# A change to a kernel

A Trainium2 kernel in raw Bass. Each change is traced through the code before it is run; then its result is given, and at the end why.

## The inputs

From the reference program:

~~~python
kernel_name = 'mk_adj_preln_d2_adj_r2_13f6dd'
~~~

The reference program's inputs, by name, type and shape:

~~~text
x: float32 [2048, 512]
adj: float32 [2048, 2048]
L0_gnn_adj_scaling_factor: float32 []
L0_gnn_weight: float32 [512, 512]
L0_gnn_wgt_alpha: float32 []
L0_gnn_act_alpha: float32 []
L0_gnn_act_alpha2: float32 []
~~~

## The kernel

This version passes the check below. Parts that the changes do not touch are left out, as marked.

~~~python
import numpy as np
import concourse.bass as bass
from concourse import mybir
from contextlib import ExitStack
P = 128
N = 2048
D = 512
T = N // P
KD = D // P
W = N // 2
B = W // P
UNITS = 2 * T
PAIR = 2 * N
DH = D // 2
RING = 4
AHEAD = 20
ACT_LEVELS = 2 ** 4 - 1
WGT_LEVELS = 2 ** 3 - 1
SA = 256.0
SG = 256.0
SZ = 32.0
GROUPS = (0, 2, 4, 8, 12, T)
LATE_GROUPS = (0, 13, T)
LATE_SUMS = (0, 2)
EVEN = (10, 12, 14, 18, 20, 22, 26)
SUMMED = EVEN
MOVED = tuple(sorted(tuple(range(3, 30, 2)) + EVEN))
ADDED = tuple(range(1, 30, 2))
TURNED = tuple(u for u in range(UNITS) if u not in MOVED)
EPS = 1e-5
def gnn_kernel(nc, x, adj, adj_scale, weight, wgt_alpha, act_alpha, act_alpha2, out):
    f32, f16, i16 = mybir.dt.float32, mybir.dt.float16, mybir.dt.int16
    ALU, ACT, AXIS = mybir.AluOpType, mybir.ActivationFunctionType, mybir.AxisListType
    ds = bass.ds
    ctx = ExitStack()
    with ctx:
        def sb(name, cols, dt=f32):
            return ctx.enter_context(nc.sbuf_tensor(name, [P, cols], dt))
        def pb(name, cols, dt=f32):
            return ctx.enter_context(nc.psum_tensor(name, [P, cols], dt))
        def sem(name):
            return ctx.enter_context(nc.semaphore(name))
        at = sb("at", T * PAIR, f16)
        feat = sb("feat", T * D)
        featp = feat[:, :].bitcast(f16)
        small = sb("small", T * D, f16)
        a_in = sb("a_in", 4 * W)
        zp = a_in[:, :].bitcast(f16)
        split = sb("split", 2 * 2 * W, f16)
        splitf = split[:, :].bitcast(f32)
        tmp = sb("tmp", 2 * D)
        ident = sb("ident", P, f16)
        ident32 = sb("ident32", P)
        mean_of = sb("mean_of", P)
        scal_row = sb("scal_row", 4)
        scal = sb("scal", 4)
        rec = sb("rec", 4)
        cst = sb("cst", 8)
        k_act, c_sup, c_out, k_wgt = cst[:, 0:1], cst[:, 1:2], cst[:, 2:3], cst[:, 3:4]
        b_wgt = cst[:, 4:5]
        st = sb("st", 8 * 6)
        mv = sb("mv", T * 2)
        mv3 = mv[:, :].rearrange("p (t two) -> p t two", two=2)
        pause = sb("pause", 1)
        var = sb("var", 2 * T)
        inv = sb("inv", 2 * T)
        c_wgt = inv[:, 0:1]
        nt1 = sb("nt1", 2 * T)
        nt2 = sb("nt2", 2 * T)
        rowsum = sb("rowsum", UNITS)
        mask = sb("mask", T)
        rd = sb("rd", T)
        shift = sb("shift", T)
        cz = sb("cz", T)
        wstat = sb("wstat", 4)
        colp = sb("colp", UNITS * B)
        late_shift = sb("late_shift", T)
        cols = sb("cols", T)
        def late(tile, off, cols, dt):
            v = at[:, tile * PAIR + off:tile * PAIR + off + cols * (2 if dt == f32 else 1)]
            return v.bitcast(f32) if dt == f32 else v
        w_raw = late(14, 0, KD * D, f32)
        w_num = late(13, 0, KD * D, f16)
        w_int = late(13, 2048, KD * D, f16)
        acc = late(15, 0, W, f32)
        def stage_no(u):
            return (MOVED.index(u) - len(MOVED)) % 3
        def stage(u, lo):
            k = stage_no(u)
            return late(14 + k // 2, 2048 * (k % 2 if k < 2 else 1) + lo * W, W, f16)
        xq = [late(12, 1024 * k, 2 * D, f16) for k in range(2)]
# ... lines 92 to 98 left out
        BANK = [ps_a[:, 0:D], ps_a[:, D:2 * D], ps_b[:, 0:D], ps_b[:, D:2 * D], ps_h[:, :], ps_m[:, :],
                ps_p[:, 0:D], ps_p[:, D:2 * D]]
        def turn_no(u):
            if u == "acc":
                return turn_no(28) + 1
            return TURNED.index(u) + (u > 28)
        def turn_bank(u):
            k = turn_no(u)
            return ps_p if k == 0 else ps_b if k % 2 and k > 1 else ps_a
        def turn_before(u):
            k = turn_no(u)
            return k - 1 if k > 3 else 0
        hT_ps_bank = [ps_h[:, :].bitcast(f16), ps_m[:, :].bitcast(f16)]
        def sup_banks(m):
            return ps_a if m and m % 2 == 0 else ps_b
        def l0_bank(r):
            if r >= 14:
                return (ps_h, ps_m)[r - 14][:, :]
            return ps_p[:, (r % 2) * D:(r % 2 + 1) * D]
# ... lines 118 to 149 left out
        turned = sem("turned")
        rs_done = sem("rs_done")
        athi = sem("athi")
        zeroed = sem("zeroed")
        acc_done = sem("acc_done")
        hi_ready = sem("hi_ready")
        lo_ready = sem("lo_ready")
        at_moved = [[sem(f"at_moved{k}{lo}") for lo in range(2)] for k in range(3)]
        atlo = sem("atlo")
        prod_done = sem("prod_done")
# ... lines 160 to 167 left out
        half_used = sem("half_used")
        z_ps = sem("z_ps")
        zhi = sem("zhi")
        z_ready = sem("z_ready")
        y_done = sem("y_done")
        y_out = sem("y_out")
        block = ctx.enter_context(nc.Block())
        x_tiles = x.rearrange("(t p) d -> p t d", p=P)
        out_tiles = out.rearrange("(t p) d -> p t d", p=P)
        feat3 = feat[:, :].rearrange("p (t d) -> p t d", d=D)
        at4 = at[:, :].rearrange("p (r two i) -> p r two i", two=2, i=N)
        def in_tile(u):
            return (6, 7, 8, 9, 12, 11, 10, 13)[(u - RING) // 2]
        def waited_in(u):
            first = 2 * (4, 5, 6, 7, 10, 9, 8, 11)[u // 2 - 6] - 4
            return first, first + 1
        def unit_in(u):
            if RING <= u < AHEAD:
                return late(in_tile(u), u % 2 * 2 * W, W, f32)
            return a_in[:, (u % RING) * W:(u % RING + 1) * W]
        def before(u):
            return u - AHEAD if u < AHEAD + RING else u - RING
        def sum_in(v):
            if v == 0:
                return splitf[:, W:2 * W]
            if v == 1:
                return tmp[:, :]
            k = (v - 2) % 4
            return a_in[:, k * W:(k + 1) * W]
        def sum_arrival(v):
            return s_pre[v] if v < 2 else s_arr[(v - 2) % 4]
        def sum_arrivals(v):
            return 16 if v < 2 else 16 * ((v - 2) // 4 + 1)
        def used(v):
            return v - v // T + 1
        def part(k, lo):
            return split[:, (2 * k + lo) * W:(2 * k + lo + 1) * W]
        def at_half(r, lo, h):
            return at[:, r * PAIR + lo * N + h * W:r * PAIR + lo * N + (h + 1) * W]
        def at_block(r, lo, j):
            return at[:, ds(r * PAIR + lo * N + j * P, P)]
        def at_across(h, lo, j):
            return at4[:, B * h:B * (h + 1), lo, j * P:(j + 1) * P]
        def g_part(t, lo):
            return featp[:, ds(t * 2 * D + lo * D, D)]
        def z_part(j, lo):
            if j < B:
                return small[:, (2 * j + lo) * D:(2 * j + lo + 1) * D]
            return zp[:, (2 * (j - B) + lo) * D:(2 * (j - B) + lo + 1) * D]
        def arr_sem(u):
            return a_arr[u] if u < AHEAD else a_arr[u % RING]
        TURNS = {r: [2 * r + 4] for r in range(2, 12)}
        TURNS.update({1: [4, 6], 12: [28, "acc"], 13: [30, 31]})
        for u in EVEN:
            TURNS[u // 2 - 2] = []
        ROW_SUMS = {2: [0], 4: [1, 2, 4], "acc": []}
        MOVES = {1: [9], 2: [10, 11], 3: [12], 4: [13, 14], 5: [15], 6: [17, 18], 7: [19, 20], 8: [21, 22],
                 9: [23, 25], 10: [26], 11: [27, 29]}
        ADD_AT = {u: (u - 7) // 2 for u in ADDED if u >= 9}
        FIRST, LAST = range(0, B // 2), range(B // 2, B)
        SUMS_OF = {5: [[(10, FIRST)], [], [(10, LAST)]], 7: [[(12, FIRST)], [(12, LAST)], []],
                   8: [[(14, FIRST)], [(14, LAST)], []], 9: [[(18, FIRST)], [(18, LAST)], []],
                   10: [[], [], [(20, FIRST)]], 11: [[], [(20, LAST)], [(22, FIRST)]],
                   12: [[], [], [(22, LAST), (26, FIRST)]], 13: [[], [], [(26, LAST)]]}
        PARTS = sum(len(place) for places in SUMS_OF.values() for place in places)
        def wait_moved(engine, u):
            k = MOVED.index(u)
            same = [w for w in MOVED[:k + 1] if stage_no(w) == stage_no(u)]
            for lo in range(2):
                engine.wait_ge(at_moved[stage_no(u)][lo], 16 * len(same))
        def arrivals(u):
            return 16 if u < AHEAD else 16 * ((u - AHEAD) // RING + 2)
        @block.sync
        def _(sp):
            def load_x(n):
                sp.dma_start(feat3[:, 2 * n:2 * n + 2, :], x_tiles[:, 2 * n:2 * n + 2, :]).then_inc(x_in[n], 16)
            def rows(u):
                sp.dma_start(unit_in(u), adj[(u // 2) * P:(u // 2 + 1) * P, (u % 2) * W:(u % 2 + 1) * W])\
                  .then_inc(arr_sem(u), 16)
            def rows_again(u):
                free_slot(before(u))
                rows(u)
            def free_slot(u):
                if u in ADDED:
                    sp.wait_ge(acc_done, ADDED.index(u) + 1)
                if u in MOVED:
                    sp.wait_ge(lo_ready, MOVED.index(u) + 1)
                else:
                    sp.wait_ge(turned, turn_no(u) + 1)
                    sp.wait_ge(rs_done, TURNED.index(u) + 1)
            def move(u):
                for lo, ready in ((0, hi_ready), (1, lo_ready)):
                    sp.wait_ge(ready, MOVED.index(u) + 1)
                    if u == 29:
                        wait_moved(sp, MOVED[-3])
                        wait_moved(sp, MOVED[-2])
                    elif u >= 12:
                        free_slot(waited_in(u)[lo])
                    sp.dma_start_transpose(at_half(u // 2, lo, u % 2).rearrange("p (b i) -> p b i", i=P), stage(u, lo))\
                      .then_inc(at_moved[stage_no(u)][lo], 16)
            def store_x1(t):
                sp.wait_ge(x1_ready, t + 1)
                sp.dma_start(out_tiles[:, t:t + 1, :], feat3[:, t:t + 1, :]).then_inc(x1_stored[t], 16)
            def sums(v):
                h, j = v // T, v % T
                sp.dma_start(sum_in(v), adj[j * P:(j + 1) * P, h * W:(h + 1) * W]).then_inc(sum_arrival(v), 16)
            for h in range(2):
                sp.dma_start(w_raw[:, 2 * h * D:2 * (h + 1) * D].rearrange("p (k d) -> p k d", d=D),
                             weight.rearrange("(k p) d -> p k d", p=P)[:, 2 * h:2 * h + 2, :]).then_inc(w_in[h], 16)
            for n in range(2):
                load_x(n)
            rows(0)
            rows(1)
            for n in range(2, T // 2):
                load_x(n)
            for u in range(2, 12):
                rows(u)
            sums(0)
            sums(1)
            sp.wait_ge(hT_ps, T // 2)
            rows(12)
            rows(13)
            move(3)
            move(5)
            sp.wait_ge(sq_ready, T // 2)
            rows(14)
            rows(15)
            move(7)
            LOADS = {9: [16], 10: [17], 11: [18], 12: [19], 13: [20], 14: [21], 15: [22], 17: [23], 20: [24], 21: [25], 22: [26],
                     23: [27], 25: [29, 28], 26: [30], 27: [31]}
            for r in range(1, 12):
                for u in MOVES[r]:
                    move(u)
                    for w in LOADS.get(u, []):
                        if w < AHEAD:
                            rows(w)
                        else:
                            rows_again(w)
            for v in range(2, 6):
                free_slot(UNITS - 6 + v)
                sums(v)
            for t in range(13):
                store_x1(t)
            for v in range(6, UNITS):
                if v in (6, 7, 8):
                    store_x1(v + 7)
                sp.wait_ge(slo, v - 3)
                sums(v)
            sp.wait_ge(z_ps, 2 * B)
            for k in range(4):
                for t in range(4 * k, 4 * k + 4):
                    sp.wait_ge(x1_stored[t], 16)
                sp.dma_start(feat3[:, 4 * k:4 * k + 4, :], out_tiles[:, 4 * k:4 * k + 4, :]).then_inc(x1_back[k], 16)
            for t in range(T - 1):
                sp.wait_ge(y_out, t + 1)
                sp.dma_start(out_tiles[:, t:t + 1, :], feat3[:, t:t + 1, :]).then_inc(out_stored, 16)
            for h in range(2):
                sp.wait_ge(y_out, T + h)
                sp.dma_start(out_tiles[:, T - 1:T, h * DH:(h + 1) * DH], feat3[:, T - 1:T, h * DH:(h + 1) * DH])\
                  .then_inc(out_stored, 16)
            sp.wait_ge(out_stored, 16 * (T + 1))
        @block.gpsimd
        def _(pool):
# ... lines 331 to 349 left out
            def link(ins):
                ins.then_inc(pool_chain, 1)
                links[0] += 1
                pool.wait_ge(pool_chain, links[0])
            for n in range(1, len(GROUPS) - 1):
                a, b = GROUPS[n], GROUPS[n + 1]
                c = slice(a + 1, b + 1)
# ... lines 357 to 361 left out
                link(nc.gpsimd.tensor_scalar(nt2[:, c], nt2[:, c], -0.25, 0.75, ALU.mult, ALU.add))
                link(nc.gpsimd.tensor_tensor(inv[:, c], inv[:, c], nt2[:, c], ALU.mult))
                nc.gpsimd.tensor_tensor(shift[:, a:b], shift[:, a:b], inv[:, c], ALU.mult).then_inc(shift_ready, 1)
            for k, u in enumerate(ADDED):
                pool.wait_ge(arr_sem(u), arrivals(u))
                if u in ADD_AT:
                    pool.wait_ge(prod_done, ADD_AT[u])
                if k == 0:
                    pool.wait_ge(lo_ready, 3)
                    nc.gpsimd.tensor_scalar(acc, unit_in(u), 0.0, 1.0, ALU.add, ALU.mult).then_inc(acc_done, 1)
                else:
                    pool.wait_ge(acc_done, k)
                    nc.gpsimd.tensor_tensor(acc, acc, unit_in(u), ALU.add).then_inc(acc_done, 1)
        @block.scalar
        def _(act):
            act.wait_ge(consts, 1)
            for n, v in ((2, act_alpha), (1, wgt_alpha), (3, act_alpha2), (0, adj_scale)):
                act.dma_start(scal_row[0:1, n:n + 1], v.partition_broadcast(1)).then_inc(scal_in, 16)
            def root(n, a, b):
                act.wait_ge(var_ready, n)
                nc.scalar.activation(nt1[:, a:b], var[:, a:b], ACT.Sqrt).then_inc(sd_ready, 1)
            def group_root(g):
                root(g + 1, GROUPS[g] + (g > 0), GROUPS[g + 1] + 1)
            def late_sqrt(g):
                root(len(GROUPS) + g, 0 if g == 0 else T + LATE_GROUPS[g], T + LATE_GROUPS[g + 1])
            def row_sum(u):
                act.wait_ge(arr_sem(u), arrivals(u))
                act.wait_ge(turned, turn_no(u) + 1)
                if u in ADDED:
                    act.wait_ge(acc_done, ADDED.index(u) + 1)
                nc.scalar.activation(unit_in(u), unit_in(u), ACT.Copy, accum_out=rowsum[:, u:u + 1]).then_inc(rs_done, 1)
            parts = [0]
            def sum_blocks(u, blocks):
                wait_moved(act, u)
                both = at4[:, u // 2, :, (u % 2) * W:(u % 2 + 1) * W].rearrange("p two (b i) -> p b two i", i=P)
                if parts[0]:
                    act.wait_ge(blocks_summed, parts[0])
                for n, b in enumerate(blocks):
                    unread = (ps_h, ps_m)[n // 2][:, n % 2 * 2 * P:(n % 2 + 1) * 2 * P]
                    last = nc.scalar.activation(unread.rearrange("p (two i) -> p two i", i=P), both[:, b, :, :],
                                                ACT.Copy, scale=1.0 / SA,
                                                accum_out=colp[:, u * B + b:u * B + b + 1])
                last.then_inc(blocks_summed, 1)
                parts[0] += 1
            def hi_rows(u):
                k = MOVED.index(u)
                act.wait_ge(arr_sem(u), arrivals(u))
                if k < 3:
                    act.wait_ge(w_ready, 2)
                else:
                    wait_moved(act, MOVED[k - 3])
                nc.scalar.activation(stage(u, 0), unit_in(u), ACT.Copy, scale=SA, accum_out=rowsum[:, u:u + 1])\
                  .then_inc(hi_ready, 1)
            def hi_turned(u):
                act.wait_ge(turned, turn_no(u) + 1)
                if 12 <= u < 28:
                    first = waited_in(u)[0]
                    if first in MOVED:
                        act.wait_ge(lo_ready, MOVED.index(first) + 1)
                    else:
                        act.wait_ge(rs_done, TURNED.index(first) + 1)
                nc.scalar.activation(at_half(u // 2, 0, u % 2), turn_bank(u)[:, :], ACT.Copy, scale=SA)\
                  .then_inc(athi, 1)
            def turn_hi(u):
                if u == 28:
                    wait_moved(act, MOVED[-3])
                    wait_moved(act, MOVED[-2])
                elif u == 30:
                    wait_moved(act, 29)
                if u != "acc":
                    hi_turned(u)
            def sum_rows(u):
                for w in ROW_SUMS.get(u, [u]):
                    row_sum(w)
            def normalise(n):
                if 2 * n in GROUPS:
                    act.wait_ge(shift_ready, GROUPS.index(2 * n) + 1)
                if n >= 2:
                    act.wait_ge(hT_ps, n - 1)
                for t in (2 * n, 2 * n + 1):
                    last = nc.scalar.activation(xq[n % 2][:, (t % 2) * D:(t % 2 + 1) * D].bitcast(i16),
                                                feat[:, t * D:(t + 1) * D],
                                                ACT.Relu, bias=shift[:, t:t + 1], scale=inv[:, t + 1:t + 2])
                last.then_inc(xn_ready, 1)
            def scale_weights_hi():
                act.wait_ge(c_wgt_ready, 1)
                nc.scalar.activation(w_num[:, 2 * D:4 * D].bitcast(i16), w_raw[:, 2 * D:4 * D], ACT.Identity,
                                     bias=b_wgt, scale=c_wgt).then_inc(w_scaled1, 1)
            def scale_support(m):
                act.wait_ge(sup_ps, m + 1)
                if m == 0:
                    act.wait_ge(factors_out, 2)
                if m >= 2:
                    act.wait_ge(sq_ready, m - 1)
                nc.scalar.activation(sq[m % 2].bitcast(i16), sup_banks(m)[:, :], ACT.Relu, scale=c_sup)\
                  .then_inc(sup_out, 1)
            def g_tile(t):
                act.wait_ge(late_ready, 1 + (t >= LATE_GROUPS[1]))
                if t >= 2:
                    act.wait_ge(g_ready, t - 1)
                else:
                    act.wait_ge(slo, 2)
                nc.scalar.activation(tmp[:, (t % 2) * D:(t % 2 + 1) * D], feat[:, t * D:(t + 1) * D], ACT.Relu,
                                     bias=late_shift[:, t:t + 1], scale=rd[:, t:t + 1]).then_inc(gt_ready, 1)
            def g_hi(t):
                act.wait_ge(x1_stored[t], 16)
                act.wait_ge(gt_ready, t + 1)
                nc.scalar.activation(g_part(t, 0), tmp[:, (t % 2) * D:(t % 2 + 1) * D], ACT.Copy).then_inc(ghi, 1)
            def sum_hi(v):
                act.wait_ge(sum_ready, v + 1)
                if v >= 2 and (v - 2) % T == T - 1:
                    act.wait_ge(z_ps, B * ((v - 2) // T + 1))
                elif v >= 2:
                    act.wait_ge(half_used, used(v - 2))
                nc.scalar.activation(part(v % 2, 0), sum_in(v), ACT.Copy).then_inc(shi, 1)
            def z_hi(t):
                act.wait_ge(z_ps, t + 1)
                nc.scalar.activation(z_part(t, 0), BANK[t % B], ACT.Copy, scale=cz[:, t:t + 1]).then_inc(zhi, 1)
            group_root(0)
            normalise(0)
            group_root(1)
            scale_weights_hi()
            hi_turned(0)
            group_root(2)
            normalise(1)
            hi_turned(1)
            normalise(2)
            scale_support(0)
            normalise(3)
            group_root(3)
            scale_support(1)
            scale_support(2)
            normalise(4)
            group_root(4)
            normalise(5)
            scale_support(3)
            normalise(6)
            normalise(7)
            scale_support(4)
            scale_support(5)
            hi_rows(3)
            scale_support(6)
            scale_support(7)
            hi_turned(2)
            hi_rows(5)
            hi_rows(7)
            for w in ROW_SUMS[2]:
                row_sum(w)
            act.wait_ge(zeroed, 1)
            act.wait_ge(hT_ready, T // 2)
            for r in range(1, 14):
                moves = MOVES.get(r, [])
                ahead, between, behind = SUMS_OF.get(r, [[], [], []])
                for u in TURNS[r][:1]:
                    turn_hi(u)
                for u, blocks in ahead:
                    sum_blocks(u, blocks)
                for u in moves[:1]:
                    hi_rows(u)
                for u in TURNS[r][:1]:
                    sum_rows(u)
                for u in TURNS[r][1:]:
                    turn_hi(u)
                    sum_rows(u)
                for u, blocks in between:
                    sum_blocks(u, blocks)
                for u in moves[1:]:
                    hi_rows(u)
                for u, blocks in behind:
                    sum_blocks(u, blocks)
                if r == 9:
                    sum_hi(0)
                if r == 11:
                    sum_hi(1)
            late_sqrt(0)
            g_tile(0)
            g_hi(0)
            g_tile(1)
            g_hi(1)
            late_sqrt(1)
            for v in range(2, T):
                g_tile(v)
                sum_hi(v)
                g_hi(v)
            sum_hi(T)
            for t in range(B - 1):
                z_hi(t)
            sum_hi(T + 1)
            z_hi(B - 1)
            for v in range(T + 2, UNITS):
                sum_hi(v)
            for t in range(B, T):
                z_hi(t)
        @block.vector
        def _(dve):
            count = [0]
            def link(ins, fill=None):
                ins.then_inc(chain, 1)
                count[0] += 1
                if fill:
                    fill()
                dve.wait_ge(chain, count[0])
            def rsqrt(n, s, fill=()):
                fill = list(fill) + [None] * (4 - len(fill))
                dve.wait_ge(sd_ready, n)
                link(nc.vector.reciprocal(s(inv), s(nt1)), fill[0])
                link(nc.vector.tensor_tensor(s(nt2), s(inv), s(inv), ALU.mult), fill[1])
                link(nc.vector.tensor_tensor(s(nt2), s(nt2), s(var), ALU.mult), fill[2])
                link(nc.vector.tensor_scalar(s(nt2), s(nt2), -0.5, 1.5, ALU.mult, ALU.add), fill[3])
            def stats(t):
                return st[:, 24 + 6 * (t % 4):30 + 6 * (t % 4)]
            seen = {}
            def bn(t):
                if t % 2 == 0:
                    dve.wait_ge(x_in[t // 2], 16)
                last = nc.vector.bn_stats(stats(t), feat[:, t * D:(t + 1) * D])
                if t % 2:
                    last.then_inc(chain, 1)
                    count[0] += 1
                    seen[t // 2] = count[0]
            def aggr(n):
                dve.wait_ge(chain, seen[n])
                for t in (2 * n, 2 * n + 1):
                    last = nc.vector.bn_aggr(mv[:, 2 * t:2 * t + 2], stats(t))
                link(last)
            def group_var(a, b):
                nc.vector.tensor_scalar(var[:, a + 1:b + 1], mv3[:, a:b, 1], EPS, k_act, ALU.add, ALU.mult).then_inc(var_ready, 1)
            def group_scale(n):
                a, b = GROUPS[n], GROUPS[n + 1]
                c = slice(a + (1 if a else 0), b + 1)
                dve.wait_ge(sd_ready, n + 1)
                link(nc.vector.reciprocal(inv[:, c], nt1[:, c]))
                link(nc.vector.tensor_tensor(nt2[:, c], inv[:, c], var[:, c], ALU.mult))
                link(nc.vector.tensor_tensor(nt2[:, c], nt2[:, c], nt1[:, c], ALU.add))
                link(nc.vector.reciprocal(inv[:, c], nt2[:, c]))
                nc.vector.scalar_tensor_tensor(shift[:, a:b], mv3[:, a:b, 0], -1.0, inv[:, a + 1:b + 1],
                                               ALU.mult, ALU.mult).then_inc(shift_ready, 1)
            def clamp_rows(m):
                dve.wait_ge(hT_ps, m + 1)
                if m >= 2:
                    dve.wait_ge(sup_ps, m - 1)
                nc.vector.tensor_scalar(hT[m % 2], hT_ps_bank[m % 2].bitcast(i16), float(ACT_LEVELS), None, ALU.min)\
                  .then_inc(hT_ready, 1)
            def clamp_support(m):
                dve.wait_ge(sup_out, m + 1)
                nc.vector.tensor_scalar(small[:, 2 * m * D:2 * (m + 1) * D], sq[m % 2].bitcast(i16), float(ACT_LEVELS),
                                        None, ALU.min).then_inc(sq_ready, 1)
            def clamp_weights(h):
                dve.wait_ge(w_scaled1 if h else w_scaled, 1)
                nc.vector.tensor_scalar(w_int[:, 2 * h * D:2 * (h + 1) * D],
                                        w_num[:, 2 * h * D:2 * (h + 1) * D].bitcast(i16),
                                        float(WGT_LEVELS), float(-WGT_LEVELS), ALU.min, ALU.max).then_inc(w_ready, 1)
            def column_sum(u):
                dve.wait_ge(athi, TURNED.index(u) + 1)
                nc.vector.tensor_reduce(colp[:, u * B:(u + 1) * B],
                                        turn_bank(u)[:, :].rearrange("p (b i) -> p b i", i=P), AXIS.X, ALU.add)
            def column_sum_late(u):
                both = at4[:, u // 2, :, (u % 2) * W:(u % 2 + 1) * W].rearrange("p two (b i) -> p b two i", i=P)
                return nc.vector.tensor_reduce(colp[:, u * B:(u + 1) * B], both, AXIS.XY, ALU.add)
            def lo_turned(u):
                dve.wait_ge(athi, TURNED.index(u) + 1)
                if 12 <= u < 28:
                    dve.wait_ge(acc_done, ADDED.index(waited_in(u)[1]) + 1)
                    dve.wait_ge(lo_ready, MOVED.index(waited_in(u)[1]) + 1)
                nc.vector.scalar_tensor_tensor(at_half(u // 2, 1, u % 2), turn_bank(u)[:, :], SA,
                                               at_half(u // 2, 0, u % 2), ALU.mult, ALU.subtract).then_inc(atlo, 1)
            def lo_rows(u):
                dve.wait_ge(hi_ready, MOVED.index(u) + 1)
                nc.vector.scalar_tensor_tensor(stage(u, 1), unit_in(u), SA, stage(u, 0), ALU.mult, ALU.subtract)\
                  .then_inc(lo_ready, 1)
            def scales():
                dve.wait_ge(scal_ps, 1)
                link(nc.vector.tensor_scalar(scal[:, :], ps_m[:, 2:6], float(P), None, ALU.mult))
                nc.vector.reciprocal(rec[:, :], scal[:, :])
                nc.vector.tensor_scalar(k_act, scal[:, 2:3], scal[:, 2:3], 0.25 / ACT_LEVELS ** 2, ALU.mult, ALU.mult)
                nc.vector.tensor_scalar(k_wgt, scal[:, 1:2], scal[:, 1:2], 0.25 / WGT_LEVELS ** 2, ALU.mult, ALU.mult)\
                  .then_inc(factors, 1)
            def weight_stats(k):
                if k % 2 == 0:
                    dve.wait_ge(w_in[k // 2], 16)
                last = nc.vector.bn_stats(st[:, 6 * k:6 * k + 6], w_raw[:, k * D:(k + 1) * D])
                if k == KD - 1:
                    last.then_inc(chain, 1)
                    count[0] += 1
                    seen["w"] = count[0]
            def weight_aggr():
                dve.wait_ge(chain, seen["w"])
                nc.vector.bn_aggr(wstat[:, 0:2], st[:, 0:6 * KD]).then_inc(wst_ready, 1)
            def weight_spread():
                dve.wait_ge(wst_ready, 1)
                dve.wait_ge(wst_ps, 1)
                link(nc.vector.tensor_tensor(wstat[:, 2:3], wstat[:, 0:1], ps_m[:, 0:1], ALU.subtract))
                nc.vector.scalar_tensor_tensor(wstat[:, 3:4], wstat[:, 2:3], wstat[:, 2:3], wstat[:, 1:2],
                                               ALU.mult, ALU.add).then_inc(wst_ready, 1)
            def weight_var():
                dve.wait_ge(factors, 1)
                dve.wait_ge(wst_ps, 2)
                nc.vector.tensor_scalar(var[:, 0:1], ps_m[:, 1:2], float(D * D) / float(D * D - 1), k_wgt,
                                        ALU.mult, ALU.mult)
            def weight_shift():
                nc.vector.tensor_scalar(b_wgt, ps_m[:, 0:1], c_wgt, -1.0, ALU.mult, ALU.mult).then_inc(c_wgt_ready, 1)
            def group_inverse(n):
                a, b = GROUPS[n], GROUPS[n + 1]
                dve.wait_ge(sd_ready, n + 1)
                nc.vector.reciprocal(inv[:, a + 1:b + 1], nt1[:, a + 1:b + 1]).then_inc(root_inverse, 1)
            weight_stats(0)
            weight_stats(1)
            weight_stats(2)
            scales()
            weight_stats(3)
            bn(0)
            weight_aggr()
            bn(1)
            weight_spread()
            aggr(0)
            bn(2)
            weight_var()
            group_var(GROUPS[0], GROUPS[1])
            bn(3)
            group_scale(0)
            aggr(1)
            weight_shift()
            group_var(GROUPS[1], GROUPS[2])
            bn(4)
            bn(5)
            bn(6)
            bn(7)
# ... lines 689 to 733 left out
            def x1_tile(r):
                dve.wait_ge(prod_done, r + 1)
                if r == 0:
                    dve.wait_ge(factors_out, 2)
                xr = feat[:, r * D:(r + 1) * D]
                nc.vector.scalar_tensor_tensor(xr, l0_bank(r), c_out, xr, ALU.mult, ALU.add).then_inc(x1_ready, 1)
                dve.wait_ge(x1_ready, r + 1)
                link(nc.vector.bn_stats(stats(r), xr))
                nc.vector.bn_aggr(mv[:, 2 * r:2 * r + 2], stats(r))
            def turned_out(u):
                if u == "acc":
                    dve.wait_ge(turned, turn_no(u) + 1)
                    nc.vector.tensor_reduce(colp[:, ADDED[1] * B:(ADDED[1] + 1) * B],
                                            turn_bank(u)[:, :].rearrange("p (b i) -> p b i", i=P), AXIS.X, ALU.add)\
                      .then_inc(atlo, 1)
                else:
                    column_sum(u)
                    lo_turned(u)
            dve.wait_ge(zeroed, 1)
            def late_var(g):
                a, b = LATE_GROUPS[g], LATE_GROUPS[g + 1]
                link(nc.vector.memset(pause[:, :], 0.0))
                nc.vector.tensor_scalar(var[:, T + a:T + b], mv3[:, a:b, 1], EPS, None, ALU.add).then_inc(var_ready, 1)
            def late_scale(g):
                a, b = LATE_GROUPS[g], LATE_GROUPS[g + 1]
                first = 0 if g == 0 else T + a
                rsqrt(len(GROUPS) + g, lambda t: t[:, first:T + b])
                link(nc.vector.tensor_tensor(inv[:, first:T + b], inv[:, first:T + b], nt2[:, first:T + b], ALU.mult))
                if g == 0:
                    link(nc.vector.tensor_tensor(inv[:, 0:T], inv[:, 0:T], mask[:, :], ALU.mult))
                    nc.vector.tensor_scalar(cz[:, :], inv[:, 0:T], 0.5 * SZ / (SA * SG), None, ALU.mult)
                link(nc.vector.scalar_tensor_tensor(rd[:, a:b], inv[:, T + a:T + b], SG, inv[:, a:b],
                                                    ALU.mult, ALU.mult))
                nc.vector.scalar_tensor_tensor(late_shift[:, a:b], mv3[:, a:b, 0], -1.0, rd[:, a:b],
                                               ALU.mult, ALU.mult).then_inc(late_ready, 1)
            def g_low(t):
                dve.wait_ge(ghi, t + 1)
                nc.vector.tensor_tensor(g_part(t, 1), tmp[:, (t % 2) * D:(t % 2 + 1) * D], g_part(t, 0),
                                        ALU.subtract).then_inc(g_ready, 1)
            def sum_unit(v):
                h, j = v // T, v % T
                u = sum_in(v)
                u3 = u.rearrange("p (t i) -> p t i", i=P)
                dve.wait_ge(sum_arrival(v), sum_arrivals(v))
                link(nc.vector.scalar_tensor_tensor(u3, u3, SA, at_across(h, 0, j), ALU.mult, ALU.add))
                last = nc.vector.tensor_tensor(u3, u3, at_across(h, 1, j), ALU.add)
                if j // B == h:
                    link(last)
                    diag = u[:, (j % B) * P:(j % B + 1) * P]
                    last = nc.vector.scalar_tensor_tensor(diag, ident[:, :], 2 * SA, diag, ALU.mult, ALU.add)
                last.then_inc(sum_ready, 1)
            def sum_lo(v):
                dve.wait_ge(shi, v + 1)
                nc.vector.tensor_tensor(part(v % 2, 1), sum_in(v), part(v % 2, 0), ALU.subtract).then_inc(slo, 1)
            def z_lo(t):
                dve.wait_ge(zhi, t + 1)
                nc.vector.scalar_tensor_tensor(z_part(t, 1), BANK[t % B], cz[:, t:t + 1], z_part(t, 0),
                                               ALU.mult, ALU.subtract).then_inc(z_ready, 1)
            for r in range(1, 14):
                now = TURNS[r]
                x1_tile(r - 1)
                for u in now[:1]:
                    turned_out(u)
                moves = MOVES.get(r, [])
                for u in moves[:1]:
                    lo_rows(u)
                for u in now[1:]:
                    turned_out(u)
                for u in moves[1:]:
                    lo_rows(u)
                if r - 3 in LATE_SUMS:
                    column_sum_late(r - 3)
                if r == 8:
                    sum_unit(0)
                if r == 9:
                    sum_lo(0)
                if r == 10:
                    sum_unit(1)
                if r == 11:
                    sum_lo(1)
            a, b = LATE_SUMS[0] * B, (LATE_SUMS[-1] + 1) * B
            link(nc.vector.memset(pause[:, :], 0.0))
            link(nc.vector.tensor_scalar(colp[:, a:b], colp[:, a:b], 1.0 / SA, None, ALU.mult))
            dve.wait_ge(blocks_summed, PARTS)
            nc.vector.tensor_reduce(cols[:, :], colp[:, :].rearrange("p (r t) -> p t r", t=T), AXIS.X, ALU.add)
            rs3 = rowsum[:, :].rearrange("p (t two) -> p t two", two=2)
            dve.wait_ge(rs_done, len(TURNED))
            dve.wait_ge(hi_ready, len(MOVED))
            for moved_sums in (rs3[:, ADDED[1] // 2:ADDED[-1] // 2 + 1, 1],
                               rs3[:, 5:14:2, 0], rs3[:, 6:11:4, 0]):
                last = nc.vector.tensor_scalar(moved_sums, moved_sums, 1.0 / SA, None, ALU.mult)
            link(last)
            link(nc.vector.tensor_tensor(nt2[:, 0:T], rs3[:, :, 0], rs3[:, :, 1], ALU.add))
            link(nc.vector.tensor_tensor(nt2[:, 0:T], nt2[:, 0:T], cols[:, :], ALU.add))
            link(nc.vector.tensor_scalar(nt2[:, 0:T], nt2[:, 0:T], 0.5, 1.0, ALU.mult, ALU.add))
            link(nc.vector.tensor_scalar(mask[:, :], nt2[:, 0:T], 0.0, None, ALU.is_gt))
            nc.vector.tensor_scalar(var[:, 0:T], nt2[:, 0:T], 1e-30, None, ALU.max)
            late_var(0)
            late_scale(0)
            x1_tile(13)
            g_low(0)
            sum_unit(2)
            g_low(1)
            x1_tile(14)
            sum_unit(3)
            x1_tile(15)
            late_var(1)
            late_scale(1)
            sum_lo(2)
            g_low(2)
            for v in range(3, T):
                if v + 1 < T:
                    sum_unit(v + 1)
                sum_lo(v)
                g_low(v)
            sum_unit(T)
            sum_unit(T + 1)
            sum_lo(T)
            for t in range(B - 1):
                z_lo(t)
            sum_lo(T + 1)
            z_lo(B - 1)
            sum_unit(T + 2)
            for v in range(T + 2, UNITS):
                if v + 1 < UNITS:
                    sum_unit(v + 1)
                sum_lo(v)
            for t in range(B, T):
                z_lo(t)
            def y_tile(n, out, products):
                dve.wait_ge(y_done, n + 1)
                nc.vector.scalar_tensor_tensor(out, products, 1.0 / (SA * SZ), out, ALU.mult, ALU.add).then_inc(y_out, 1)
            for t in range(T - 1):
                dve.wait_ge(x1_back[t // 4], 16)
                y_tile(t, feat[:, t * D:(t + 1) * D], BANK[t % 2])
            for h in range(2):
                y_tile(T - 1 + h, feat[:, (T - 1) * D + h * DH:(T - 1) * D + (h + 1) * DH], BANK[1 + h][:, 0:DH])
        @block.tensor
        def _(pe):
            pe.wait_ge(consts, 5)
            pe.wait_ge(scal_in, 64)
            nc.tensor.matmul(ps_m[:, 2:6], mean_of[:, :], scal_row[:, :], start=True, stop=True).then_inc(scal_ps, 1)
            for n, col in enumerate((0, 3)):
                pe.wait_ge(wst_ready, n + 1)
                nc.tensor.matmul(ps_m[:, n:n + 1], mean_of[:, :], wstat[:, col:col + 1], start=True, stop=True)\
                  .then_inc(wst_ps, 1)
            def keep_warm(products):
                for _ in range(products):
                    nc.tensor.matmul(ps_b[:, D:D + P], mean_of[:, :], mean_of[:, :], start=True, stop=True)
            def support(m):
                pe.wait_ge(hT_ready, m + 1)
                if m == 2:
                    pe.wait_ge(atlo, 2)
                elif m:
                    pe.wait_ge(sup_out, max(m - 1, 1))
                for t in range(2):
                    for k in range(KD):
                        last = nc.tensor.matmul(sup_banks(m)[:, t * D:(t + 1) * D],
                                                hT[m % 2][:, (t * KD + k) * P:(t * KD + k + 1) * P],
                                                w_int[:, k * D:(k + 1) * D], start=(k == 0), stop=(k == KD - 1))
                last.then_inc(sup_ps, 1)
            def transpose_rows(n):
                pe.wait_ge(xn_ready, n + 1)
                if n == 1:
                    pe.wait_ge(c_wgt_ready, 1)
                if n >= 2:
                    pe.wait_ge(hT_ready, n - 1)
                for k in range(2 * KD):
                    last = nc.tensor.transpose(hT_ps_bank[n % 2][:, k * P:(k + 1) * P], xq[n % 2][:, k * P:(k + 1) * P],
                                               ident[:, :])
                last.then_inc(hT_ps, 1)
            def turn(u):
                if u == "acc":
                    pe.wait_ge(acc_done, len(ADDED))
                else:
                    pe.wait_ge(arr_sem(u), arrivals(u))
# ... lines 910 to 918 left out
            def layer0(r, js):
                if js[0] == 0:
                    if 2 <= r < 14:
                        pe.wait_ge(x1_ready, r - 1)
                    if 2 * r in MOVED:
                        wait_moved(pe, 2 * r)
                    else:
                        pe.wait_ge(atlo, turn_no(2 * r) + 1 if r else 2)
                if js[0] <= B <= js[-1]:
                    if 2 * r + 1 in MOVED:
                        wait_moved(pe, 2 * r + 1)
                    else:
# ... lines 931 to 969 left out
            for r in range(1, 14):
# ... lines 971 to 973 left out
                layer0(r, list(range(0, 4)))
                if len(now) > 1:
                    turn(now[1])
                layer0(r, list(range(4, 10)))
                if len(now) > 2:
                    turn(now[2])
                layer0(r, list(range(10, T)))
# ... lines 981 to 983 left out
            def second(h, first, k, j, v):
# ... lines 985 to 987 left out
                for t in (0, 1, 2, 3, 6, 7, 4, 5) if first and h == 0 else range(B):
                    if first:
                        if h == 0:
                            if t == 0:
                                pe.wait_ge(atlo, len(TURNED) + 1)
                            if t >= 4:
                                pe.wait_ge(x1_ready, (15, 16, 13, 14)[t - 4])
# ... lines 995 to 1000 left out
            def second_last(h, k, j, v):
                pe.wait_ge(slo, v + 1)
                if h == 0:
                    pe.wait_ge(g_ready, j + 1)
                for t in range(B):
                    for lo, g_lo in ((0, 0), (0, 1), (1, 0)):
                        last = nc.tensor.matmul(BANK[t], part(k, lo)[:, t * P:(t + 1) * P], g_part(j, g_lo),
                                                start=False, stop=(lo == 1))
                    last.then_inc(z_ps, 1)
            def sweep(h):
                v = T * h
                second(h, True, 0, 0, v)
                second(h, False, 1, 1, v + 1)
                with pe.Fori(1, T // 2 - 1) as c:
                    for k in range(2):
                        second(h, False, k, 2 * c + k, v + 2 * c + k)
                second(h, False, 0, T - 2, v + T - 2)
                second_last(h, 1, T - 1, v + T - 1)
# ... lines 1019 to 1039 left out
            def third_half(h):
                pe.wait_ge(y_out, T - 2)
                for j in range(T):
                    for lo, z_lo in ((0, 0), (0, 1), (1, 0)):
                        last = nc.tensor.matmul(BANK[1 + h][:, 0:DH], at_block(T - 1, lo, j),
                                                z_part(j, z_lo)[:, h * DH:(h + 1) * DH],
                                                start=(j == 0 and lo + z_lo == 0), stop=(j == T - 1 and lo == 1))
                last.then_inc(y_done, 1)
            third_half(0)
            third_half(1)
_INS = ["x", "adj", "L0_gnn_adj_scaling_factor", "L0_gnn_weight", "L0_gnn_wgt_alpha", "L0_gnn_act_alpha",
        "L0_gnn_act_alpha2"]
def kernel(**inputs):
# ... lines 1053 to 1056 left out
    for name in _INS:
# ... lines 1058 to 1061 left out
        args.append(nc.dram_tensor(f"in_{name}", a.shape, mybir.dt.from_np(a.dtype), kind="ExternalInput").ap())
    args.append(nc.dram_tensor("out_0", (N, D), mybir.dt.float32, kind="ExternalOutput").ap())
# ... lines 1064 to 1067 left out
~~~

## The check

Each version is built for the chip and then run in the instruction-level simulator with its race detector on. The run must end, and the outputs must be finite and agree with the reference within bounds. A version can fail by a data race, a semaphore race, a deadlock, NaN or inf, wrong values, a read of memory that it has not written, or a refusal by the build. The simulator fills memory that was never written with NaN and refuses most reads of bytes that still belong to an earlier tile.

## Change 1, to the kernel above

~~~diff
--- before.py
+++ after.py
@@ -23,7 +23,6 @@
 LATE_GROUPS = (0, 13, T)
 LATE_SUMS = (0, 2)
 EVEN = (10, 12, 14, 18, 20, 22, 26)
-SUMMED = EVEN
 MOVED = tuple(sorted(tuple(range(3, 30, 2)) + EVEN))
 ADDED = tuple(range(1, 30, 2))
 TURNED = tuple(u for u in range(UNITS) if u not in MOVED)
@@ -230,11 +229,11 @@
                    10: [[], [], [(20, FIRST)]], 11: [[], [(20, LAST)], [(22, FIRST)]],
                    12: [[], [], [(22, LAST), (26, FIRST)]], 13: [[], [], [(26, LAST)]]}
         PARTS = sum(len(place) for places in SUMS_OF.values() for place in places)
-        def wait_moved(engine, u):
+        def wait_moved(engine, u, halves=(0, 1)):
             k = MOVED.index(u)
             same = [w for w in MOVED[:k + 1] if stage_no(w) == stage_no(u)]
-            for lo in range(2):
-                engine.wait_ge(at_moved[stage_no(u)][lo], 16 * len(same))
+            for half in halves:
+                engine.wait_ge(at_moved[stage_no(u)][half], 16 * len(same))
         def arrivals(u):
             return 16 if u < AHEAD else 16 * ((u - AHEAD) // RING + 2)
         @block.sync
@@ -259,8 +258,7 @@
                 for lo, ready in ((0, hi_ready), (1, lo_ready)):
                     sp.wait_ge(ready, MOVED.index(u) + 1)
                     if u == 29:
-                        wait_moved(sp, MOVED[-3])
-                        wait_moved(sp, MOVED[-2])
+                        wait_moved(sp, MOVED[lo - 3], (1,))
                     elif u >= 12:
                         free_slot(waited_in(u)[lo])
                     sp.dma_start_transpose(at_half(u // 2, lo, u % 2).rearrange("p (b i) -> p b i", i=P), stage(u, lo))\
@@ -424,8 +422,7 @@
                   .then_inc(athi, 1)
             def turn_hi(u):
                 if u == 28:
-                    wait_moved(act, MOVED[-3])
-                    wait_moved(act, MOVED[-2])
+                    wait_moved(act, MOVED[-3], (0,))
                 elif u == 30:
                     wait_moved(act, 29)
                 if u != "acc":
@@ -529,9 +526,9 @@
                     hi_rows(u)
                 for u, blocks in behind:
                     sum_blocks(u, blocks)
-                if r == 9:
+                if r == 8:
                     sum_hi(0)
-                if r == 11:
+                if r == 10:
                     sum_hi(1)
             late_sqrt(0)
             g_tile(0)
@@ -620,6 +617,8 @@
                 return nc.vector.tensor_reduce(colp[:, u * B:(u + 1) * B], both, AXIS.XY, ALU.add)
             def lo_turned(u):
                 dve.wait_ge(athi, TURNED.index(u) + 1)
+                if u == 28:
+                    wait_moved(dve, MOVED[-2], (0,))
                 if 12 <= u < 28:
                     dve.wait_ge(acc_done, ADDED.index(waited_in(u)[1]) + 1)
                     dve.wait_ge(lo_ready, MOVED.index(waited_in(u)[1]) + 1)
@@ -803,13 +802,15 @@
                     lo_rows(u)
                 if r - 3 in LATE_SUMS:
                     column_sum_late(r - 3)
+                if r == 7:
+                    wait_moved(dve, 14)
+                    wait_moved(dve, 15)
+                    sum_unit(0)
                 if r == 8:
-                    sum_unit(0)
+                    sum_lo(0)
                 if r == 9:
-                    sum_lo(0)
+                    sum_unit(1)
                 if r == 10:
-                    sum_unit(1)
-                if r == 11:
                     sum_lo(1)
             a, b = LATE_SUMS[0] * B, (LATE_SUMS[-1] + 1) * B
             link(nc.vector.memset(pause[:, :], 0.0))
~~~

### Trace

1. The diff, in order.
   - `SUMMED` is deleted; it was an alias of `EVEN`.
   - `wait_moved` gains `halves=(0, 1)`.
   - SP `move(29)` waits for one half per DMA: unit 26 half 1, then unit 27 half 1.
   - ACT `turn_hi(28)` waits only for unit 26 half 0. It used to wait for both halves of 26 and 27.
   - ACT `sum_hi(0)` moves from r=9 to 8, and `sum_hi(1)` from 11 to 10.
   - DVE `lo_turned(28)` gains a wait for unit 27 half 0.
   - DVE `sum_unit(0)`, `sum_lo(0)`, `sum_unit(1)` and `sum_lo(1)` each move one r earlier, to 7, 8, 9 and 10. Waits on moves 14 and 15 are added before the first.

2. `SUMMED` has no printed use, and `EVEN` supplies `MOVED`, so the deletion changes nothing in the printed code. With the default `halves`, `wait_moved` issues the old waits.

3. Tables. `MOVED` is 3,5,7,9,10,11,12,13,14,15,17,18,19,20,21,22,23,25,26,27,29, which is 21 entries, so the stage is index % 3. Stage 0 holds 3,9,12,15,19,22,26. Stage 1 holds 5,10,13,17,20,23,27. Stage 2 holds 7,11,14,18,21,25,29. In fp16 columns of tile 14, stage 0 hi is 0..1023, stage 0 lo 1024..2047, stage 1 hi 2048..3071 and stage 1 lo 3072..4095.

4. `move(29)`: the hi destination `at_half(14, 0, 1)` is columns 1024..2047, the bytes of `stage(26, 1)`. The only reader there is the lo DMA of 26, covered by at_moved[0][1] ≥ 112. The lo destination, 3072..4095, is `stage(27, 1)`, covered by at_moved[1][1] ≥ 112. `MOVED[lo - 3]` gives 26 and 27. These two waits cover every reader.

5. `lo_turned(28)` writes 2048..3071, which is `stage(27, 0)`. The hi DMA of 27 reads it and is now waited for. DVE itself reads it in `lo_rows(27)` at r=11, before its own wait for `x1_ready` ≥ 12 in `x1_tile(11)` at r=12, and `move(27)` lo needs its `lo_ready`. Could the new DVE wait deadlock? SP's `move(27)` hi needs hi_ready 20 and `free_slot(18)`; the earlier `rows_again(30)` needs lo_ready of 26. All precede DVE r=12, so there is no cycle.

6. Do units 14 and 15 arrive by DVE r=7? Their `lo_rows` run at r=4 and r=5. `move(14)` and `move(15)` wait on `waited_in` = (6, 7), freed long before. `sum_unit(0)` reads `at_across(0, lo, 0)`: tiles 0 to 7, columns 0..127, i.e. even units 0..14. Unit 14 is at_moved[2] ≥ 48. Unit 12 lies in stage 0 and is under the wait for 15 (≥ 64). Unit 10 is in stage 1: `hi_rows(13)` waits for move 10 on ACT before `hi_rows(14)`, so move 14 comes after it. The turned units are ordered by `athi`, or written by DVE itself at r ≤ 2, ahead of its own waits for `x1_ready` in the later `x1_tile` calls. The reads are covered.

7. Shifted pipeline: `sum_lo(0)` at DVE r=8 waits for shi ≥ 1 from ACT's r=8 end. ACT reaches it through `hi_rows(21)` and `hi_rows(22)`, whose stage waits are 18 and 19, with `lo_rows` at DVE r=6 and r=7. No cycle. `sum_hi(1)` overwrites `part(1, 0)`, which overlaps `sum_in(0)`; it waits for sum_ready ≥ 2, given by `sum_unit(1)` at r=9, after `sum_lo(0)`. That reuse remains ordered.

8. `hi_turned(28)` writes `at_half(14, 0, 0)`, columns 0..1023, the bytes of `stage(26, 0)`. Its readers are two: the hi DMA of 26, and DVE in `lo_rows(26)`, which has `stage(u, 0)` as the subtrahend. The new wait at_moved[0][0] ≥ 112 covers the DMA. Does anything order the DVE read? The hi DMA is gated by `hi_ready` ≥ 19 and `free_slot(18)` (lo_ready ≥ 12), not by lo_ready ≥ 19. The removed half-1 wait had carried lo_ready ≥ 19, since the lo DMA starts only after it.

9. Other paths from `lo_rows(26)` (DVE r=10, after `x1_tile(9)` and `turned_out(24)`) to ACT r=12:
   - `sum_hi(1)` used to sit at ACT r=11 and wait for `sum_unit(1)` of DVE r=10, placed after `lo_rows(26)`. Now that sum is at DVE r=9, before it. This second path is gone too.
   - `hi_rows(27)` waits for moves of 23, and `hi_rows(29)` for moves of 25; these give lo_ready 17 and 18.
   - The arrivals of 27 and 29 pass `free_slot(23)` and `free_slot(25)`, again at most 18. The arrival of 28 follows `free_slot(24)`: turned and rs_done.
   - SP before `move(26)` hi: `move(25)` lo gives lo_ready 18, no more.
   - `sum_blocks(20)` and `sum_blocks(22)` wait for older moves.

10. The path through `turned` ≥ 9: PE reaches `turn(28)` in its r=12. `layer0(11)` waits for x1_ready ≥ 10, raised by `x1_tile(9)`, at the head of DVE r=10 and before `lo_rows(26)`. Its move waits are units 22 and 23. `layer0(12)` waits for x1_ready ≥ 11, which would cover the read, but the later turns are placed between printed `layer0` calls, and the slot for the first turn is the omitted lines before `layer0(r, range(0, 4))`. `turn_before(28)` is 7; even atlo 8 is raised by unit 24, before `lo_rows(26)`. The bodies of `turn` and the loop head are partly left out, so a further wait there cannot be excluded.

11. In time, DVE r=10 normally runs well ahead of ACT r=12, so values would likely be right. The ordering still has to come from a semaphore. The Trainium skill's architecture overview says the engines run independently, synchronized only through semaphores, and that unsynchronized access to the same memory is a real hazard. DVE's read of columns 0..1023 of tile 14 and ACT's write to them have no printed link.

12. Weighing: the moved sums, `move(29)` and `lo_turned(28)` hold. The one fault found is the write-after-read on `stage(26, 0)` between `lo_rows(26)` and `hi_turned(28)`, both of whose former orderings this change removes. The forecast is a data race reported there; the remaining doubt is an unseen PE wait.

Verdict before the run: it fails with a data race (chance of passing: 27 in 100).

### Result

The version failed with a data race.

~~~text
RaceCondition: Single-core race (core 0)
WRITE(at) without proper synchronization with prior op READ(at) which is DVE instruction #148, but this WRITE is only synchronized with DVE instructions through #143.
Prior Instruction I-1362 : DVE TensorScalarPtr wait:S[hi_ready]>=19 out=[dt.float16@at_set+58368:[[65536, 128], [1, 1024]]] in=[dt.float32@a_in_set+2048:[[4096, 128], [1, 1024]], 256, dt.float16@at_set+57344:[[65536, 128], [1, 1024]]] op0=AluOpType.mult reverse0=False op1=AluOpType.subtract reverse1=False apply_transpose=False is_tensor_scalar_addr=False is_scalar_tensor_tensor=True is_tensor_tensor_scan=False negate_second_output=False  update:S[lo_ready]++1
Current Instruction I-808 : ACT Activation wait:S[turned]>=9 out=[dt.float16@at_set+57344:[[65536, 128], [1, 1024]]] in=[dt.float32@ps_a_set:[[1024, 128], [1, 1024]], 0, 256, 0] func=ActivationFunctionType.Copy  update:S[athi]++1
~~~

## Trying a fix

Step 8 found it: `lo_rows(26)`, DVE #148, reads `at` from 57344 = 14 * 4096; `hi_turned(28)` overwrites it on ACT, ordered only through #143. The dropped half-1 wait was the lost link. ACT needs `lo_ready` ≥ 19; waiting for that alone keeps the waits split.

~~~diff
--- before.py
+++ after.py
@@ -424,4 +424,5 @@
                 if u == 28:
                     wait_moved(act, MOVED[-3], (0,))
+                    act.wait_ge(lo_ready, MOVED.index(MOVED[-3]) + 1)
                 elif u == 30:
                     wait_moved(act, 29)
~~~

`MOVED.index(26)` is 18, so ACT waits for the nineteenth `lo_ready`, which the reading instruction itself raises. DVE raises it at r=10 from data that ACT made ready at r=10, before ACT's wait at r=12, so no cycle appears. The split waits for unit 27, and those in `move(29)`, still cover the DMA reads they are for. The remaining risk is a second lost ordering behind the first report, perhaps in left-out lines; it looks small. Chance of passing: 90 in 100.

The patched version passed the check.

The run confirms that one wait for `lo_ready` 19 clears the reported race; the patched version was not run on a chip. The patch cures the fault: 19 is raised by the reading instruction itself. It gives up only an ACT write ahead of that read. "The dropped half-1 wait was the lost link" is too narrow: the dropped waits for 27 carried the order too, and so did `sum_hi(1)` while `sum_unit(1)` still ran at r=10, after `lo_rows(26)`.

## Why change 1 failed

The deciding rule, from the message and the Trainium skill's architecture overview, is that a read and a write of the same bytes on different engines need an order that comes from a semaphore, directly or through a chain of waits. Before the change, the waits for 27 also protected the read, because SP passes `rows_again(30)`, with `free_slot(26)`, before `move(27)`. A chip is exposed: if ACT ran first, `lo_rows(26)` would subtract the wrong high part. How often that would happen was not run.

The trace in hindsight. The trace's forecast was right, for the real cause. Steps 8 and 9 decided it.

Step 12 is false in "both of whose former orderings". More than two were removed. Besides 26 half 1 and `sum_hi(1)`, each half of the wait for 27 carried the read.

Step 10 rested on left-out lines of `turn` and the PE loop head. The message settles that doubt: no unseen wait ordered the read. Step 11's "normally runs well ahead" was a guess, and no run shows it. The patched version passed with no second fault reported.

To carry over. When a wait is narrowed, or a step that raises or waits for a semaphore is moved, list every reader of the bytes that are overwritten after it, other engines' included. Then find for each the wait, or the chain of waits, that proves its read finished.
